# A change to a kernel

A Trainium2 kernel in Tile for eight cores. Each change is traced through the code before it is run; then its result is given, and at the end why.

## The inputs

From the reference program:

~~~python
kernel_name = 'mk_cond_resid_d2_seqx_r4_c0d4d3'
_drawn_inputs = setup_float32
def setup_float32(seed: int=0):
    np.random.seed(seed)
    _w = jnp.asarray
    def _rec_inputs():
        import jax
        import jax.numpy as jnp
        _rk = jax.random.key(0)
        x = -0.0003929 + 0.9999 * jax.random.normal(jax.random.fold_in(_rk, 1), (64, 64, 256), jnp.float32)
        _lenS = 64 - jax.random.randint(jax.random.fold_in(_rk, 7), (64,), 0, max(1, 64 // 4) + 1, jnp.int32)
        _lenS2 = 64 - jax.random.randint(jax.random.fold_in(_rk, 8), (64,), 0, max(1, 64 // 4) + 1, jnp.int32)
        cond_1024 = 0.00782532 + 1.00527 * jax.random.normal(jax.random.fold_in(_rk, 11), (64, 256), jnp.float32)
        return (x, cond_1024)
    x, cond_1024 = _rec_inputs()
    def _L0_cond_setup():
        import jax, jax.numpy as jnp
        import numpy as np
        EPS = 1e-08
        key = jax.random.key(0)
        ks = jax.random.split(key, 8)
        B, S, D, H = (8, 512, 256, 256)
        scale = 1.0 / np.sqrt(D)
        return {'input_seq': jax.random.normal(ks[0], (B, S, D), dtype=jnp.float32), 'initial_hidden': jax.random.normal(ks[1], (B, H), dtype=jnp.float32), 'W_f': jax.random.normal(ks[2], (H, D), dtype=jnp.float32) * scale, 'b_f': jnp.zeros((H,), dtype=jnp.float32), 'W_i': jax.random.normal(ks[3], (H, D), dtype=jnp.float32) * scale, 'b_i': jnp.zeros((H,), dtype=jnp.float32), 'W_h': jax.random.normal(ks[4], (H, D), dtype=jnp.float32) * scale, 'b_h': jnp.zeros((H,), dtype=jnp.float32)}
    _L0_cond_all = _L0_cond_setup()
    _L0_cond_in = {k: v for k, v in _L0_cond_all.items() if k in ('W_f', 'b_f', 'W_i', 'b_i', 'W_h', 'b_h')}
    del _L0_cond_all
    def _L1_cond_setup():
        import jax, jax.numpy as jnp
        import numpy as np
        N, T, D, H = (128, 128, 256, 256)
        key = jax.random.key(0)
        k1, k2, k3, k4 = jax.random.split(key, 4)
        x = jax.random.normal(k1, (N, T, D), dtype=jnp.float32)
        h0 = jax.random.normal(k2, (N, H), dtype=jnp.float32)
        Wx = jax.random.normal(k3, (D, H), dtype=jnp.float32) / np.sqrt(D)
        Wh = jax.random.normal(k4, (H, H), dtype=jnp.float32) / np.sqrt(H)
        b = jnp.zeros((H,), dtype=jnp.float32)
        return {'x': x, 'h0': h0, 'Wx': Wx, 'Wh': Wh, 'b': b}
    _L1_cond_all = _L1_cond_setup()
    _L1_cond_in = {k: v for k, v in _L1_cond_all.items() if k in ('Wx', 'Wh', 'b')}
    del _L1_cond_all
    return {'x': x, 'cond_1024': cond_1024, 'L0_cond_W_f': _L0_cond_in['W_f'], 'L0_cond_b_f': _L0_cond_in['b_f'], 'L0_cond_W_i': _L0_cond_in['W_i'], 'L0_cond_b_i': _L0_cond_in['b_i'], 'L0_cond_W_h': _L0_cond_in['W_h'], 'L0_cond_b_h': _L0_cond_in['b_h'], 'L1_cond_Wx': _L1_cond_in['Wx'], 'L1_cond_Wh': _L1_cond_in['Wh'], 'L1_cond_b': _L1_cond_in['b']}
def setup_float32(seed=0):
    import zlib
    import numpy as np
    out = dict(_drawn_inputs(seed))
    spreads = {'L0_cond_b_f': (0.0, 0.8),
     'L0_cond_b_i': (0.0, 0.8),
     'L0_cond_b_h': (0.0, 0.8),
     'L1_cond_b': (0.0, 0.1)}
    factors = {}
    for name, (base, spread) in spreads.items():
        noise = np.random.default_rng([zlib.crc32(name.encode()), seed]).standard_normal(out[name].shape)
        drawn = base * np.exp(spread * noise) if base else spread * noise
        out[name] = jnp.asarray(drawn.astype(out[name].dtype))
    for name, factor in factors.items():
        out[name] = (out[name] * factor).astype(out[name].dtype)
    return out
def setup_inputs():
    return {k: jnp.asarray(v).astype(jnp.bfloat16) for k, v in setup_float32(0).items()}
~~~

## The kernel

This version passes the check below.

~~~python
import concourse.bass as bass
import concourse.tile as tile
from concourse import mybir
BF = mybir.dt.bfloat16
F32 = mybir.dt.float32
AF = mybir.ActivationFunctionType
OP = mybir.AluOpType
ET = mybir.EngineType
EPS = 1e-8
SC = 2.0 ** 104
B = 8
CHUNKS = [(0, 4), (4, 8), (8, 16), (16, 32), (32, 48), (48, 64)]
OUTS = [(0, 16), (16, 32), (32, 48), (48, 60), (60, 64)]
def input_shard_spec():
    c = ("core_a", "core_b", "hbm")
    return {"x": (c, None, None), "cond_1024": (c, None)}
def flat(t):
    return t.rearrange("p a b -> p (a b)")
def kernel(tc, ins, outs):
    nc = tc.nc
    out = outs[0]
    x, cond = ins["x"], ins["cond_1024"]
    groups = [list(range(8))]
    with (
        tc.sbuf_pool(name="sb", bufs=1) as sb,
        tc.psum_pool(name="pxp", bufs=2) as pxp,
        tc.psum_pool(name="pw", bufs=4) as pw,
        tc.manual_schedule(engines={ET.PE, ET.Activation}),
    ):
        T = lambda shape, dt, name: sb.tile(shape, dt, name=name)
        x_n = T([128, 4, 256], BF, "x_n")
        w_n = {g: T([128, 2, 256], BF, "wn_" + g) for g in "fih"}
        wx, wh = T([128, 2, 256], BF, "wx"), T([128, 2, 256], BF, "wh")
        cnd = T([8, 256], BF, "cnd")
        bias = T([128, 128], BF, "bias")
        def ldw(eng, dst, name):
            eng.dma_start(out=dst[:], in_=ins[name][:, :].rearrange("(c p) d -> p c d", p=128))
        nc.sync.dma_start(out=x_n[:, 0, :], in_=x[:, 0:16, :])
        ldw(nc.scalar, w_n["f"], "L0_cond_W_f")
        nc.gpsimd.memset(bias[:], 0.0)
        ldw(nc.gpsimd, w_n["i"], "L0_cond_W_i")
        for q in (3, 2, 1):
            nc.sync.dma_start(out=x_n[:, q, :], in_=x[:, q * 16:(q + 1) * 16, :])
        for i, n in enumerate(("L0_cond_b_f", "L0_cond_b_i", "L0_cond_b_h", "L1_cond_b")):
            nc.gpsimd.dma_start(out=bias[2 * i:2 * i + 2, :], in_=ins[n][:].rearrange("(c p) -> c p", p=128))
        ldw(nc.scalar, w_n["h"], "L0_cond_W_h")
        nc.gpsimd.dma_start(out=cnd[:], in_=cond[:, :])
        ldw(nc.scalar, wx, "L1_cond_Wx")
        ldw(nc.sync, wh, "L1_cond_Wh")
        warm = T([128, 512], BF, "warm")
        nc.vector.memset(warm[:], 0.0)
        ident = T([128, 128], BF, "ident")
        nc.vector.memset(ident[:], 1.0)
        nc.gpsimd.affine_select(out=ident[:], in_=ident[:], compare_op=OP.is_equal, fill=0.0, base=0,
                                pattern=[[-1, 128]], channel_multiplier=1)
        sel = T([128, 8, 128], BF, "sel")
        nc.vector.memset(sel[:], 1.0)
        nc.gpsimd.affine_select(out=sel[:], in_=sel[:], compare_op=OP.is_equal, fill=0.0, base=0,
                                pattern=[[-1, 8], [0, 128]], channel_multiplier=1)
        selv = sel[:].rearrange("p g t -> p (g t)")
        gpad, dg, pg = (T([128, 145], F32, n) for n in ("gpad", "dg", "pg"))
        nc.gpsimd.memset(gpad[:], 0.0)
        nc.gpsimd.memset(dg[:], 0.0)
        nc.gpsimd.memset(dg[:, 9::9], 1.0)
        ck = []
        for i, (t0, t1) in enumerate(CHUNKS):
            n = t1 - t0
            w = n + 1
            d = {"af": T([128, 16 * w + 1], F32, f"af{i}"), "df": T([128, 16, w], F32, f"df{i}"),
                 "wp": T([128, 16, w], F32, f"wp{i}"), "w": w}
            same = [e for e in ck if e["w"] == w]
            if same:
                d["dr"], d["mk"] = same[0]["dr"], same[0]["mk"]
            else:
                d["dr"], d["mk"] = T([128, 16 * w + 1], F32, f"dr{i}"), T([128, 16, w], F32, f"mk{i}")
                nc.gpsimd.memset(d["dr"][:], 0.0)
                nc.gpsimd.memset(d["dr"][:, w::w], 1.0)
                nc.gpsimd.memset(d["mk"][:], 1.0)
                nc.gpsimd.memset(d["mk"][:, :, 0], 0.0)
            nc.gpsimd.memset(d["df"][:, :, 1:], 0.0)
            nc.gpsimd.memset(d["af"][:, 0::w], 0.0)
            nc.gpsimd.memset(d["wp"][:, :, 0], 0.0)
            ck.append(d)
        wps = pw.tile([128, 512], F32, name="wps", tag="w")
        for i in range(5):
            nc.tensor.matmul(wps[:], warm[:, 0:128], warm[:], start=True, stop=True, skip_group_check=True)
        xT = T([128, 4, 2, 128], BF, "xT")
        wT = {}
        def tx(q):
            ps = pw.tile([128, 2, 128], BF, name="xT_ps", tag="w")
            for dc in range(2):
                nc.tensor.transpose(ps[:, dc, :], x_n[:, q, dc * 128:(dc + 1) * 128], ident[:])
            nc.vector.tensor_copy(xT[:, q], ps[:])
        def tw(g, eng):
            ps = pw.tile([128, 2, 256], BF, name="wT_ps", tag="w")
            for hc in range(2):
                for dc in range(2):
                    nc.tensor.transpose(ps[:, dc, hc * 128:(hc + 1) * 128], w_n[g][:, hc, dc * 128:(dc + 1) * 128], ident[:])
            wT[g] = T([128, 2, 256], BF, "wT_" + g)
            if eng is nc.scalar:
                nc.scalar.copy(wT[g][:], ps[:])
            else:
                eng.tensor_copy(wT[g][:], ps[:])
        s_all, n_all = T([128, 16, 64], F32, "s_all"), T([128, 16, 64], F32, "n_all")
        m2, n2 = T([128, 16, 32], F32, "m2"), T([128, 16, 32], F32, "n2")
        m4, n4 = T([128, 16, 16], F32, "m4"), T([128, 16, 16], F32, "n4")
        sg, c_sb = {}, T([128, 16, 64], F32, "c_sb")
        def gates(q):
            gps = pw.tile([128, 4, 128], F32, name="gps", tag="w")
            nc.tensor.matmul(gps[:].rearrange("p a b -> p (a b)"), bias[:], selv[:, 0:512], start=True, stop=False, skip_group_check=True)
            for gi, g in enumerate("fi"):
                for hc in range(2):
                    for dc in range(2):
                        nc.tensor.matmul(gps[:, gi * 2 + hc, :], wT[g][:, dc, hc * 128:(hc + 1) * 128], xT[:, q, dc, :], start=False, stop=(dc == 1), skip_group_check=True)
            sg[q] = T([128, 512], F32, f"sg{q}")
            nc.scalar.activation(sg[q][:], flat(gps[:]), AF.Sigmoid)
            sv, nv = s_all[:, :, q * 16:(q + 1) * 16], n_all[:, :, q * 16:(q + 1) * 16]
            fg, ig = sg[q][:, 0:256].rearrange("p (s t) -> p s t", t=16), sg[q][:, 256:512].rearrange("p (s t) -> p s t", t=16)
            nc.vector.scalar_tensor_tensor(sv, ig, EPS, fg, OP.add, OP.add)
            nc.vector.scalar_tensor_tensor(nv, sv, EPS, fg, OP.mult, OP.add)
            for src, d2, d4 in ((sv, m2, m4), (nv, n2, n4)):
                a2 = d2[:, :, q * 8:(q + 1) * 8]
                nc.gpsimd.tensor_tensor(a2, src[:, :, 0::2], src[:, :, 1::2], OP.mult)
                nc.gpsimd.tensor_tensor(d4[:, :, q * 4:(q + 1) * 4], a2[:, :, 0::2], a2[:, :, 1::2], OP.mult)
        def cand(q):
            cp = pw.tile([128, 2, 128], F32, name="cp", tag="w")
            nc.tensor.matmul(flat(cp[:]), bias[:], selv[:, 512:768], start=True, stop=False, skip_group_check=True)
            for hc in range(2):
                for dc in range(2):
                    nc.tensor.matmul(cp[:, hc, :], wT["h"][:, dc, hc * 128:(hc + 1) * 128], xT[:, q, dc, :], start=False, stop=(dc == 1), skip_group_check=True)
            nc.scalar.copy(c_sb[:, :, q * 16:(q + 1) * 16], cp[:].rearrange("p a (b t) -> p (a b) t", t=16))
        tx(0)
        tw("f", nc.scalar)
        tw("i", nc.vector)
        gates(0)
        for q in (3, 2, 1):
            tx(q)
            gates(q)
        h0_ps = pw.tile([128, 2, 8], BF, name="h0_ps", tag="w")
        for c in range(2):
            nc.tensor.transpose(h0_ps[:, c, :], cnd[:, c * 128:(c + 1) * 128], ident[0:8, 0:8])
        h0 = T([128, 2, 8], BF, "h0")
        nc.scalar.copy(h0[:], h0_ps[:])
        tw("h", nc.scalar)
        for q in range(4):
            cand(q)
        xTs = xT[:].rearrange("p q c (b t) -> p q (c b) t", t=16)
        x1 = T([128, 2, 64, 8], BF, "x1")
        H = T([128, 2, 64, 8], BF, "H")
        x1v = x1[:].rearrange("p c t b -> p c b t")
        carry = {"c": flat(h0[:]), "s": None}
        def pre(i):
            t0, t1 = CHUNKS[i]
            n, q, o = t1 - t0, t0 // 16, t0 % 16
            d = ck[i]
            w = d["w"]
            ig = sg[q][:, 256:512].rearrange("p (s t) -> p s t", t=16)[:, :, o:o + n]
            r = T([128, 16, n], F32, f"r{i}")
            nc.vector.reciprocal(r[:], s_all[:, :, t0:t1])
            af3 = d["af"][:, 0:16 * w].rearrange("p (s w) -> p s w", w=w)
            nc.gpsimd.tensor_tensor(af3[:, :, 1:], n_all[:, :, t0:t1], r[:], OP.mult)
            v = T([128, 16, n], F32, f"v{i}")
            nc.gpsimd.tensor_tensor(v[:], ig, r[:], OP.mult)
            nc.gpsimd.tensor_tensor(v[:], v[:], c_sb[:, :, t0:t1], OP.mult)
            pk = T([128, 16 * w + 1], F32, f"pk{i}")
            nc.vector.tensor_tensor_scan(pk[:, 16 * w:0:-1], d["af"][:, 16 * w:0:-1], d["dr"][:, 16 * w:0:-1], 0.0, OP.mult, OP.add)
            nc.gpsimd.tensor_copy(d["df"][:, :, 0], carry["c"])
            ch = T([128, 16, w], F32, f"ch{i}")
            nc.vector.tensor_tensor_scan(flat(ch[:]), d["af"][:, 0:16 * w], flat(d["df"][:]), 0.0, OP.mult, OP.add)
            carry["c"] = ch[:, :, n]
            pk3 = pk[:, 0:16 * w].rearrange("p (s w) -> p s w", w=w)
            eng = nc.vector if i == 0 else nc.gpsimd
            eng.tensor_tensor(d["wp"][:, :, 1:], v[:], pk3[:, :, 1:], OP.mult)
            cw = T([128, 16, w], F32, f"cw{i}")
            nc.vector.tensor_tensor_scan(flat(cw[:]), flat(d["mk"][:]), flat(d["wp"][:]), 0.0, OP.mult, OP.add)
            xc = T([128, 16, n], F32, f"xc{i}")
            nc.gpsimd.tensor_tensor(xc[:], ch[:, :, 1:], xTs[:, q, :, o:o + n], OP.add)
            d.update(cw=cw, xc=xc)
        pgv = pg[:, 1:145].rearrange("p (s e) -> p s e", e=9)
        PGI = {4: 0, 8: 1, 16: 2, 32: 4, 48: 6, 64: 8}
        def post(i):
            t0, t1 = CHUNKS[i]
            n = t1 - t0
            d = ck[i]
            e = PGI[t1]
            hs = T([128, 16, n], F32, f"hs{i}")
            nc.vector.tensor_tensor(hs[:], d["cw"][:, :, 1:], pgv[:, :, e:e + 1].to_broadcast([128, 16, n]), OP.mult)
            xc = d["xc"]
            if carry["s"] is not None:
                nc.gpsimd.tensor_tensor(xc[:], xc[:], carry["s"].to_broadcast([128, 16, n]), OP.add)
            nc.vector.tensor_tensor(x1v[:, :, :, t0:t1], hs[:].rearrange("p (c b) t -> p c b t", b=8), xc[:].rearrange("p (c b) t -> p c b t", b=8), OP.add)
            cs = T([128, 16, 1], F32, f"cs{i}")
            if carry["s"] is None:
                carry["s"] = hs[:, :, n - 1:n]
            else:
                nc.gpsimd.tensor_tensor(cs[:], carry["s"], hs[:, :, n - 1:n], OP.add)
                carry["s"] = cs[:]
        pre(0)
        m8, n8 = T([128, 16, 8], F32, "m8"), T([128, 16, 8], F32, "n8")
        for d4, d8 in ((m4, m8), (n4, n8)):
            nc.gpsimd.tensor_copy(d8[:, :, 0:1], d4[:, :, 1:2])
            nc.vector.scalar_tensor_tensor(d8[:, :, 1:8], d4[:, :, 2::2], SC, d4[:, :, 3::2], OP.mult, OP.mult)
        nc.vector.reciprocal(m8[:], m8[:])
        nc.vector.tensor_tensor(gpad[:, 0:144].rearrange("p (s e) -> p s e", e=9)[:, :, 1:], n8[:], m8[:], OP.mult)
        nc.vector.tensor_tensor_scan(pg[:, 144:0:-1], gpad[:, 144:0:-1], dg[:, 144:0:-1], 0.0, OP.mult, OP.add)
        post(0)
        xps = {}
        def xp_mm(i, j):
            t0, t1 = CHUNKS[i]
            n = t1 - t0
            xps[i, j] = pxp.tile([128, n, 8], F32, name=f"xp{j}", tag=f"xp{j}")
            of = xps[i, j][:].rearrange("p t b -> p (t b)")
            nc.tensor.matmul(of, bias[:], sel[:, 6 + j, 0:n * 8], start=True, stop=False, skip_group_check=True)
            for k in range(2):
                nc.tensor.matmul(of, wx[:, k, j * 128:(j + 1) * 128], x1[:, k, t0:t1, :].rearrange("p t b -> p (t b)"), start=False, stop=False, skip_group_check=True)
        prev = [h0[:, 0, :], h0[:, 1, :]]
        fill = {}
        for i, (t0, t1) in enumerate(CHUNKS[1:], 1):
            fill.setdefault(t0 - 2, []).append(lambda i=i: xp_mm(i, 0))
            fill.setdefault(t0 - 1, []).append(lambda i=i: xp_mm(i, 1))
        xp_mm(0, 0)
        xp_mm(0, 1)
        evs = [T([64, u1 - u0, 256], BF, f"ev{i}") for i, (u0, u1) in enumerate(OUTS)]
        cctx = tc.collective(replica_groups=groups, shared_outs=[e[:] for e in evs], sems=len(OUTS))
        cc = cctx.__enter__()
        ops = {}
        def out_mm(i, c, part):
            u0, u1 = OUTS[i]
            m = (u1 - u0) * 8
            if i not in ops:
                ops[i] = pw.tile([128, 256], F32, name="op", tag="w")
            src = (x1, H)[part]
            nc.tensor.matmul(ops[i][0:m, c * 128:(c + 1) * 128], src[:, c, u0:u1, :].rearrange("p t b -> p (t b)"), ident[:], start=(part == 0 and c == 0), stop=(part == 1), skip_group_check=True)
        def send(i):
            u0, u1 = OUTS[i]
            m = (u1 - u0) * 8
            mine = T([m, 256], BF, f"mine{i}")
            nc.vector.tensor_copy(mine[:], ops[i][0:m, :])
            inc = cc.remote_dma_broadcast_einops(evs[i][:], mine[:], remote_sem=cc.sems[i], repeat="R (t b) f -> S (R b) t f", sizes={"b": 8})
            cc.wait_inc(cc.sems[i], inc, acquire=[evs[i][:]])
            nc.sync.dma_start(out=out[:, u0:u1, :], in_=evs[i][:])
        for i, (u0, u1) in enumerate(OUTS):
            a = min(u1 - 1, 62)
            fill.setdefault(a - 1, []).append(lambda i=i: (out_mm(i, 0, 0), out_mm(i, 1, 0)))
            fill.setdefault(u1, []).append(lambda i=i: (out_mm(i, 0, 1), out_mm(i, 1, 1), send(i)))
        nxt = 1
        for i, (t0, t1) in enumerate(CHUNKS):
            if i + 1 < len(CHUNKS):
                pre(i + 1)
                post(i + 1)
            for t in range(t0, t1):
                for j, k in ((0, 0), (0, 1), (1, 0), (1, 1)):
                    nc.tensor.matmul(xps[i, j][:, t - t0, :], wh[:, k, j * 128:(j + 1) * 128], prev[k], start=False, stop=(t == t1 - 1 and k == 1), skip_group_check=True)
                for j in range(2):
                    nc.scalar.activation(H[:, j, t, :], xps[i, j][:, t - t0, :], AF.Tanh)
                prev = [H[:, 0, t, :], H[:, 1, t, :]]
                for f in fill.get(t, ()):
                    f()
        for f in fill[64]:
            f()
        cctx.__exit__(None, None, None)
~~~

## The check

Each version is built for the chip and then run in the instruction-level simulator with its race detector on. The run must end, and the outputs must be finite and agree with the reference within bounds. A version can fail by a data race, a semaphore race, a deadlock, NaN or inf, wrong values, a read of memory that it has not written, or a refusal by the build. The simulator fills memory that was never written with NaN and refuses most reads of bytes that still belong to an earlier tile. Tile gives a tile its slot at its first write; tiles of one tag take their slots in the order in which the code first writes them, while other ready work may be reordered; a deadlock over slots is found when the kernel is built.

## Change 1, to the kernel above

~~~diff
--- before.py
+++ after.py
@@ -10,7 +10,8 @@
 SC = 2.0 ** 104
 B = 8
 CHUNKS = [(0, 4), (4, 8), (8, 16), (16, 32), (32, 48), (48, 64)]
-OUTS = [(0, 16), (16, 32), (32, 48), (48, 60), (60, 64)]
+OUTS = [(0, 16), (16, 32), (32, 48), (48, 58), (58, 62), (62, 64)]
+EARLY = 8
 def input_shard_spec():
     c = ("core_a", "core_b", "hbm")
     return {"x": (c, None, None), "cond_1024": (c, None)}
@@ -24,235 +25,262 @@
     with (
         tc.sbuf_pool(name="sb", bufs=1) as sb,
         tc.psum_pool(name="pxp", bufs=2) as pxp,
-        tc.psum_pool(name="pw", bufs=4) as pw,
-        tc.manual_schedule(engines={ET.PE, ET.Activation}),
+        tc.psum_pool(name="pw", bufs=2) as pw,
+        tc.psum_pool(name="pc", bufs=1) as pc,
+        tc.manual_schedule(engines={ET.PE, ET.Activation, ET.DVE, ET.Pool, ET.SP}),
     ):
         T = lambda shape, dt, name: sb.tile(shape, dt, name=name)
+        V, A, G, P = nc.vector, nc.scalar, nc.gpsimd, nc.tensor
+        def psx(shape, dt, name, tag):
+            return pxp.tile(shape, dt, name=name, tag=tag)
+        def mm(o, l, r, start, stop):
+            P.matmul(o, l, r, start=start, stop=stop, skip_group_check=True)
         x_n = T([128, 4, 256], BF, "x_n")
         w_n = {g: T([128, 2, 256], BF, "wn_" + g) for g in "fih"}
         wx, wh = T([128, 2, 256], BF, "wx"), T([128, 2, 256], BF, "wh")
         cnd = T([8, 256], BF, "cnd")
-        bias = T([128, 128], BF, "bias")
+        bA, bB = T([128, 128], BF, "bA"), T([128, 128], BF, "bB")
+        ident, warm = T([128, 128], BF, "ident"), T([128, 256], BF, "warm")
+        tiny = T([128, 1], F32, "tiny")
         def ldw(eng, dst, name):
             eng.dma_start(out=dst[:], in_=ins[name][:, :].rearrange("(c p) d -> p c d", p=128))
-        nc.sync.dma_start(out=x_n[:, 0, :], in_=x[:, 0:16, :])
-        ldw(nc.scalar, w_n["f"], "L0_cond_W_f")
-        nc.gpsimd.memset(bias[:], 0.0)
-        ldw(nc.gpsimd, w_n["i"], "L0_cond_W_i")
-        for q in (3, 2, 1):
-            nc.sync.dma_start(out=x_n[:, q, :], in_=x[:, q * 16:(q + 1) * 16, :])
-        for i, n in enumerate(("L0_cond_b_f", "L0_cond_b_i", "L0_cond_b_h", "L1_cond_b")):
-            nc.gpsimd.dma_start(out=bias[2 * i:2 * i + 2, :], in_=ins[n][:].rearrange("(c p) -> c p", p=128))
-        ldw(nc.scalar, w_n["h"], "L0_cond_W_h")
-        nc.gpsimd.dma_start(out=cnd[:], in_=cond[:, :])
-        ldw(nc.scalar, wx, "L1_cond_Wx")
+        def ldb(eng, dst, row, name):
+            eng.dma_start(out=dst[row:row + 2, :], in_=ins[name][:].rearrange("(c p) -> c p", p=128))
+        V.memset(ident[:], 1.0)
+        V.memset(bA[:], 0.0)
+        V.memset(warm[:], 0.0)
+        V.memset(tiny[:], 0.0)
+        V.memset(bB[:], 0.0)
+        ldw(G, w_n["i"], "L0_cond_W_i")
+        G.affine_select(out=ident[:], in_=ident[:], compare_op=OP.is_equal, fill=0.0, base=0,
+                        pattern=[[-1, 128]], channel_multiplier=1)
+        ldb(G, bA, 2, "L0_cond_b_i")
+        xr = x[:, :, :].rearrange("b (h q) d -> (b h) q d", q=4)
+        nc.sync.dma_start(out=x_n[:, 0:2, :], in_=xr[:, 0:2, :])
+        ldw(A, w_n["f"], "L0_cond_W_f")
+        nc.sync.dma_start(out=x_n[:, 2:4, :], in_=xr[:, 2:4, :])
+        ldb(A, bA, 0, "L0_cond_b_f")
+        ldw(nc.sync, w_n["h"], "L0_cond_W_h")
+        ldw(nc.sync, wx, "L1_cond_Wx")
         ldw(nc.sync, wh, "L1_cond_Wh")
-        warm = T([128, 512], BF, "warm")
-        nc.vector.memset(warm[:], 0.0)
-        ident = T([128, 128], BF, "ident")
-        nc.vector.memset(ident[:], 1.0)
-        nc.gpsimd.affine_select(out=ident[:], in_=ident[:], compare_op=OP.is_equal, fill=0.0, base=0,
-                                pattern=[[-1, 128]], channel_multiplier=1)
-        sel = T([128, 8, 128], BF, "sel")
-        nc.vector.memset(sel[:], 1.0)
-        nc.gpsimd.affine_select(out=sel[:], in_=sel[:], compare_op=OP.is_equal, fill=0.0, base=0,
-                                pattern=[[-1, 8], [0, 128]], channel_multiplier=1)
-        selv = sel[:].rearrange("p g t -> p (g t)")
+        ldb(G, bB, 0, "L0_cond_b_h")
+        G.dma_start(out=cnd[:], in_=cond[:, :])
+        ldb(G, bB, 2, "L1_cond_b")
+        A.activation(tiny[:], tiny[:], AF.Sigmoid)
         gpad, dg, pg = (T([128, 145], F32, n) for n in ("gpad", "dg", "pg"))
-        nc.gpsimd.memset(gpad[:], 0.0)
-        nc.gpsimd.memset(dg[:], 0.0)
-        nc.gpsimd.memset(dg[:, 9::9], 1.0)
-        ck = []
-        for i, (t0, t1) in enumerate(CHUNKS):
-            n = t1 - t0
-            w = n + 1
-            d = {"af": T([128, 16 * w + 1], F32, f"af{i}"), "df": T([128, 16, w], F32, f"df{i}"),
-                 "wp": T([128, 16, w], F32, f"wp{i}"), "w": w}
-            same = [e for e in ck if e["w"] == w]
-            if same:
-                d["dr"], d["mk"] = same[0]["dr"], same[0]["mk"]
-            else:
-                d["dr"], d["mk"] = T([128, 16 * w + 1], F32, f"dr{i}"), T([128, 16, w], F32, f"mk{i}")
-                nc.gpsimd.memset(d["dr"][:], 0.0)
-                nc.gpsimd.memset(d["dr"][:, w::w], 1.0)
-                nc.gpsimd.memset(d["mk"][:], 1.0)
-                nc.gpsimd.memset(d["mk"][:, :, 0], 0.0)
-            nc.gpsimd.memset(d["df"][:, :, 1:], 0.0)
-            nc.gpsimd.memset(d["af"][:, 0::w], 0.0)
-            nc.gpsimd.memset(d["wp"][:, :, 0], 0.0)
-            ck.append(d)
-        wps = pw.tile([128, 512], F32, name="wps", tag="w")
-        for i in range(5):
-            nc.tensor.matmul(wps[:], warm[:, 0:128], warm[:], start=True, stop=True, skip_group_check=True)
+        V.memset(gpad[:], 0.0)
+        V.memset(dg[:], 0.0)
+        V.memset(dg[:, 9::9], 1.0)
+        pads = {}
+        for w in sorted({t1 - t0 + 1 for t0, t1 in CHUNKS}):
+            eng = V if w < 17 else G
+            pads[w] = d = {"dr": T([128, 16 * w + 1], F32, f"dr{w}"), "mk": T([128, 16, w], F32, f"mk{w}"),
+                           "df": T([128, 16, w], F32, f"df{w}"), "af": T([128, 16 * w + 1], F32, f"af{w}"),
+                           "wp": T([128, 16, w], F32, f"wp{w}")}
+            eng.memset(d["dr"][:], 0.0)
+            eng.memset(d["mk"][:], 1.0)
+            eng.memset(d["mk"][:, :, 0], 0.0)
+            eng.memset(d["df"][:], 0.0)
+            eng.memset(d["af"][:, 0::w], 0.0)
+            eng.memset(d["wp"][:, :, 0], 0.0)
+        V.memset(pads[5]["dr"][:, 5::5], 1.0)
+        x1 = T([128, 2, 78, 8], BF, "x1")
+        H = T([128, 2, 78, 8], BF, "H")
+        G.memset(x1[:, :, 64:78, :], 0.0)
+        G.memset(H[:, :, 64:78, :], 0.0)
+        wps = pw.tile([128, 256], F32, name="wps", tag="w")
+        for i in range(9):
+            mm(wps[:], warm[:, 0:128], warm[:], True, True)
         xT = T([128, 4, 2, 128], BF, "xT")
         wT = {}
         def tx(q):
-            ps = pw.tile([128, 2, 128], BF, name="xT_ps", tag="w")
+            ps = psx([128, 2, 128], BF, "xT_ps", "xp1")
             for dc in range(2):
-                nc.tensor.transpose(ps[:, dc, :], x_n[:, q, dc * 128:(dc + 1) * 128], ident[:])
-            nc.vector.tensor_copy(xT[:, q], ps[:])
+                P.transpose(ps[:, dc, :], x_n[:, q, dc * 128:(dc + 1) * 128], ident[:])
+            V.tensor_copy(xT[:, q], ps[:])
         def tw(g, eng):
-            ps = pw.tile([128, 2, 256], BF, name="wT_ps", tag="w")
+            ps = psx([128, 2, 256], BF, "wT_ps", "xp0")
             for hc in range(2):
                 for dc in range(2):
-                    nc.tensor.transpose(ps[:, dc, hc * 128:(hc + 1) * 128], w_n[g][:, hc, dc * 128:(dc + 1) * 128], ident[:])
+                    P.transpose(ps[:, dc, hc * 128:(hc + 1) * 128], w_n[g][:, hc, dc * 128:(dc + 1) * 128], ident[:])
             wT[g] = T([128, 2, 256], BF, "wT_" + g)
-            if eng is nc.scalar:
-                nc.scalar.copy(wT[g][:], ps[:])
+            if eng is A:
+                A.copy(wT[g][:], ps[:])
             else:
                 eng.tensor_copy(wT[g][:], ps[:])
-        s_all, n_all = T([128, 16, 64], F32, "s_all"), T([128, 16, 64], F32, "n_all")
-        m2, n2 = T([128, 16, 32], F32, "m2"), T([128, 16, 32], F32, "n2")
+        def rows(g, n, rep):
+            return ident[:, g:g + n].unsqueeze(2).to_broadcast([128, n, rep])
+        s_all, n_all = T([128, 4, 256], F32, "s_all"), T([128, 4, 256], F32, "n_all")
+        sg = T([128, 4, 512], F32, "sg")
+        m2, n2 = T([128, 2, 256], F32, "m2"), T([128, 2, 256], F32, "n2")
         m4, n4 = T([128, 16, 16], F32, "m4"), T([128, 16, 16], F32, "n4")
-        sg, c_sb = {}, T([128, 16, 64], F32, "c_sb")
+        m8, n8 = T([128, 16, 8], F32, "m8"), T([128, 16, 8], F32, "n8")
         def gates(q):
             gps = pw.tile([128, 4, 128], F32, name="gps", tag="w")
-            nc.tensor.matmul(gps[:].rearrange("p a b -> p (a b)"), bias[:], selv[:, 0:512], start=True, stop=False, skip_group_check=True)
+            mm(gps[:], bA[:], rows(0, 4, 128), True, False)
             for gi, g in enumerate("fi"):
                 for hc in range(2):
                     for dc in range(2):
-                        nc.tensor.matmul(gps[:, gi * 2 + hc, :], wT[g][:, dc, hc * 128:(hc + 1) * 128], xT[:, q, dc, :], start=False, stop=(dc == 1), skip_group_check=True)
-            sg[q] = T([128, 512], F32, f"sg{q}")
-            nc.scalar.activation(sg[q][:], flat(gps[:]), AF.Sigmoid)
-            sv, nv = s_all[:, :, q * 16:(q + 1) * 16], n_all[:, :, q * 16:(q + 1) * 16]
-            fg, ig = sg[q][:, 0:256].rearrange("p (s t) -> p s t", t=16), sg[q][:, 256:512].rearrange("p (s t) -> p s t", t=16)
-            nc.vector.scalar_tensor_tensor(sv, ig, EPS, fg, OP.add, OP.add)
-            nc.vector.scalar_tensor_tensor(nv, sv, EPS, fg, OP.mult, OP.add)
-            for src, d2, d4 in ((sv, m2, m4), (nv, n2, n4)):
-                a2 = d2[:, :, q * 8:(q + 1) * 8]
-                nc.gpsimd.tensor_tensor(a2, src[:, :, 0::2], src[:, :, 1::2], OP.mult)
-                nc.gpsimd.tensor_tensor(d4[:, :, q * 4:(q + 1) * 4], a2[:, :, 0::2], a2[:, :, 1::2], OP.mult)
-        def cand(q):
-            cp = pw.tile([128, 2, 128], F32, name="cp", tag="w")
-            nc.tensor.matmul(flat(cp[:]), bias[:], selv[:, 512:768], start=True, stop=False, skip_group_check=True)
+                        mm(gps[:, gi * 2 + hc, :], wT[g][:, dc, hc * 128:(hc + 1) * 128], xT[:, q, dc, :], False, dc == 1)
+            A.activation(sg[:, q], flat(gps[:]), AF.Sigmoid)
+        def sn(q):
+            fg, ig = sg[:, q, 0:256], sg[:, q, 256:512]
+            V.scalar_tensor_tensor(s_all[:, q], ig, EPS, fg, OP.add, OP.add)
+            V.scalar_tensor_tensor(n_all[:, q], s_all[:, q], EPS, fg, OP.mult, OP.add)
+        def up(d4, d8):
+            G.tensor_copy(d8[:, :, 0:1], d4[:, :, 1:2])
+            V.scalar_tensor_tensor(d8[:, :, 1:8], d4[:, :, 2::2], SC, d4[:, :, 3::2], OP.mult, OP.mult)
+        tw("i", A)
+        tx(0)
+        tw("f", V)
+        tx(1)
+        gates(0)
+        tx(2)
+        gates(1)
+        tx(3)
+        sn(0)
+        tw("h", A)
+        gates(2)
+        sn(1)
+        G.tensor_tensor(n2[:, 0], n_all[:, 0], n_all[:, 1], OP.mult)
+        V.tensor_tensor(m2[:, 0], s_all[:, 0], s_all[:, 1], OP.mult)
+        gates(3)
+        sn(2)
+        sn(3)
+        G.tensor_tensor(n2[:, 1], n_all[:, 2], n_all[:, 3], OP.mult)
+        G.tensor_tensor(flat(n4[:]), n2[:, 0], n2[:, 1], OP.mult)
+        V.tensor_tensor(m2[:, 1], s_all[:, 2], s_all[:, 3], OP.mult)
+        V.tensor_tensor(flat(m4[:]), m2[:, 0], m2[:, 1], OP.mult)
+        cps = pc.tile([128, 4, 2, 128], F32, name="cps")
+        for qq in (0, 2):
+            mm(cps[:, qq:qq + 2].rearrange("p q c t -> p c q t"), bB[:], ident[:, 0:2].unsqueeze(2).unsqueeze(3).to_broadcast([128, 2, 2, 128]), True, False)
             for hc in range(2):
                 for dc in range(2):
-                    nc.tensor.matmul(cp[:, hc, :], wT["h"][:, dc, hc * 128:(hc + 1) * 128], xT[:, q, dc, :], start=False, stop=(dc == 1), skip_group_check=True)
-            nc.scalar.copy(c_sb[:, :, q * 16:(q + 1) * 16], cp[:].rearrange("p a (b t) -> p (a b) t", t=16))
-        tx(0)
-        tw("f", nc.scalar)
-        tw("i", nc.vector)
-        gates(0)
-        for q in (3, 2, 1):
-            tx(q)
-            gates(q)
-        h0_ps = pw.tile([128, 2, 8], BF, name="h0_ps", tag="w")
+                    mm(cps[:, qq:qq + 2, hc, :], wT["h"][:, dc, hc * 128:(hc + 1) * 128], xT[:, qq:qq + 2, dc, :], False, dc == 1)
+        h0_ps = psx([128, 2, 8], BF, "h0_ps", "xp1")
         for c in range(2):
-            nc.tensor.transpose(h0_ps[:, c, :], cnd[:, c * 128:(c + 1) * 128], ident[0:8, 0:8])
+            P.transpose(h0_ps[:, c, :], cnd[:, c * 128:(c + 1) * 128], ident[0:8, 0:8])
         h0 = T([128, 2, 8], BF, "h0")
-        nc.scalar.copy(h0[:], h0_ps[:])
-        tw("h", nc.scalar)
-        for q in range(4):
-            cand(q)
-        xTs = xT[:].rearrange("p q c (b t) -> p q (c b) t", t=16)
-        x1 = T([128, 2, 64, 8], BF, "x1")
-        H = T([128, 2, 64, 8], BF, "H")
+        A.copy(h0[:], h0_ps[:])
+        lr = T([128, 64, EARLY - 1], F32, "lr")
+        A.activation(lr[:], s_all[:].rearrange("p q (s h) -> p (q s) h", h=16)[:, :, 1:EARLY], AF.Ln)
+        A.activation(lr[:], lr[:], AF.Exp, scale=-1.0)
+        def tv(t, h0_, h1_):
+            return t.rearrange("p q (s h) -> p s h q", h=16)[:, :, h0_:h1_, :]
+        xTs = xT[:].rearrange("p q c t -> p q (c t)")
+        cpv = cps[:].rearrange("p q c t -> p q (c t)")
         x1v = x1[:].rearrange("p c t b -> p c b t")
-        carry = {"c": flat(h0[:]), "s": None}
-        def pre(i):
+        pgv = pg[:, 1:145].rearrange("p (s e) -> p s e", e=9)
+        PGI = {4: 0, 8: 1, 16: 2, 24: 3, 32: 4, 40: 5, 48: 6, 56: 7, 64: 8}
+        st = {"c": flat(h0[:]), "s": None}
+        def head(i):
             t0, t1 = CHUNKS[i]
-            n, q, o = t1 - t0, t0 // 16, t0 % 16
-            d = ck[i]
-            w = d["w"]
-            ig = sg[q][:, 256:512].rearrange("p (s t) -> p s t", t=16)[:, :, o:o + n]
-            r = T([128, 16, n], F32, f"r{i}")
-            nc.vector.reciprocal(r[:], s_all[:, :, t0:t1])
-            af3 = d["af"][:, 0:16 * w].rearrange("p (s w) -> p s w", w=w)
-            nc.gpsimd.tensor_tensor(af3[:, :, 1:], n_all[:, :, t0:t1], r[:], OP.mult)
+            n, a, b = t1 - t0, t0 // 4, t1 // 4
+            d = dict(pads[n + 1])
+            w = n + 1
+            v4 = lambda t: t[:].rearrange("p s (h q) -> p s h q", q=4)
+            if i == 0 or b > EARLY:
+                r = T([128, 16, n], F32, f"r{i}")
+                V.reciprocal(v4(r), tv(s_all[:], a, b))
+                rv = v4(r)
+            else:
+                rv = lr[:].rearrange("p (q s) h -> p s h q", q=4)[:, :, a - 1:b - 1, :]
+            af4 = d["af"][:, 0:16 * w].rearrange("p (s w) -> p s w", w=w)[:, :, 1:].rearrange("p s (h q) -> p s h q", q=4)
+            G.tensor_tensor(af4, tv(n_all[:], a, b), rv, OP.mult)
             v = T([128, 16, n], F32, f"v{i}")
-            nc.gpsimd.tensor_tensor(v[:], ig, r[:], OP.mult)
-            nc.gpsimd.tensor_tensor(v[:], v[:], c_sb[:, :, t0:t1], OP.mult)
+            G.tensor_tensor(v4(v), tv(sg[:, :, 256:512], a, b), rv, OP.mult)
+            G.tensor_copy(d["df"][:, :, 0], st["c"])
+            ch = T([128, 16, w], F32, f"ch{i}")
+            V.tensor_tensor_scan(flat(ch[:]), d["af"][:, 0:16 * w], flat(d["df"][:]), 0.0, OP.mult, OP.add)
+            st["c"] = ch[:, :, n]
+            V.tensor_tensor(v4(v), v4(v), tv(cpv, a, b), OP.mult)
+            xc = T([128, 16, n], F32, f"xc{i}")
+            G.tensor_tensor(v4(xc), ch[:, :, 1:].rearrange("p s (h q) -> p s h q", q=4), tv(xTs, a, b), OP.add)
             pk = T([128, 16 * w + 1], F32, f"pk{i}")
-            nc.vector.tensor_tensor_scan(pk[:, 16 * w:0:-1], d["af"][:, 16 * w:0:-1], d["dr"][:, 16 * w:0:-1], 0.0, OP.mult, OP.add)
-            nc.gpsimd.tensor_copy(d["df"][:, :, 0], carry["c"])
-            ch = T([128, 16, w], F32, f"ch{i}")
-            nc.vector.tensor_tensor_scan(flat(ch[:]), d["af"][:, 0:16 * w], flat(d["df"][:]), 0.0, OP.mult, OP.add)
-            carry["c"] = ch[:, :, n]
+            if i:
+                G.tensor_copy(d["dr"][:, w::w], pgv[:, :, PGI[t1]])
+            V.tensor_tensor_scan(pk[:, 16 * w:0:-1], d["af"][:, 16 * w:0:-1], d["dr"][:, 16 * w:0:-1], 0.0, OP.mult, OP.add)
             pk3 = pk[:, 0:16 * w].rearrange("p (s w) -> p s w", w=w)
-            eng = nc.vector if i == 0 else nc.gpsimd
-            eng.tensor_tensor(d["wp"][:, :, 1:], v[:], pk3[:, :, 1:], OP.mult)
+            V.tensor_tensor(d["wp"][:, :, 1:], v[:], pk3[:, :, 1:], OP.mult)
+            if i:
+                V.tensor_copy(d["wp"][:, :, 0], st["s"])
             cw = T([128, 16, w], F32, f"cw{i}")
-            nc.vector.tensor_tensor_scan(flat(cw[:]), flat(d["mk"][:]), flat(d["wp"][:]), 0.0, OP.mult, OP.add)
-            xc = T([128, 16, n], F32, f"xc{i}")
-            nc.gpsimd.tensor_tensor(xc[:], ch[:, :, 1:], xTs[:, q, :, o:o + n], OP.add)
-            d.update(cw=cw, xc=xc)
-        pgv = pg[:, 1:145].rearrange("p (s e) -> p s e", e=9)
-        PGI = {4: 0, 8: 1, 16: 2, 32: 4, 48: 6, 64: 8}
-        def post(i):
+            V.tensor_tensor_scan(flat(cw[:]), flat(d["mk"][:]), flat(d["wp"][:]), 0.0, OP.mult, OP.add)
+            return n, t0, t1, cw, xc
+        def tail(i, hd):
+            n, t0, t1, cw, xc = hd
+            hs = cw[:, :, 1:]
+            if i == 0:
+                h_ = T([128, 16, n], F32, "hs0")
+                V.tensor_tensor(h_[:], hs, pgv[:, :, 0:1].to_broadcast([128, 16, n]), OP.mult)
+                hs = h_[:]
+            st["s"] = hs[:, :, n - 1]
+            V.tensor_tensor(x1v[:, :, :, t0:t1], hs.rearrange("p (c b) t -> p c b t", b=8), xc[:].rearrange("p (c b) t -> p c b t", b=8), OP.add)
+        up(m4, m8)
+        V.reciprocal(m8[:], m8[:])
+        hd = head(0)
+        up(n4, n8)
+        V.tensor_tensor(gpad[:, 0:144].rearrange("p (s e) -> p s e", e=9)[:, :, 1:], n8[:], m8[:], OP.mult)
+        V.tensor_tensor_scan(pg[:, 144:0:-1], gpad[:, 144:0:-1], dg[:, 144:0:-1], 0.0, OP.mult, OP.add)
+        tail(0, hd)
+        xps = {}
+        def xp_bias(i, j):
             t0, t1 = CHUNKS[i]
-            n = t1 - t0
-            d = ck[i]
-            e = PGI[t1]
-            hs = T([128, 16, n], F32, f"hs{i}")
-            nc.vector.tensor_tensor(hs[:], d["cw"][:, :, 1:], pgv[:, :, e:e + 1].to_broadcast([128, 16, n]), OP.mult)
-            xc = d["xc"]
-            if carry["s"] is not None:
-                nc.gpsimd.tensor_tensor(xc[:], xc[:], carry["s"].to_broadcast([128, 16, n]), OP.add)
-            nc.vector.tensor_tensor(x1v[:, :, :, t0:t1], hs[:].rearrange("p (c b) t -> p c b t", b=8), xc[:].rearrange("p (c b) t -> p c b t", b=8), OP.add)
-            cs = T([128, 16, 1], F32, f"cs{i}")
-            if carry["s"] is None:
-                carry["s"] = hs[:, :, n - 1:n]
-            else:
-                nc.gpsimd.tensor_tensor(cs[:], carry["s"], hs[:, :, n - 1:n], OP.add)
-                carry["s"] = cs[:]
-        pre(0)
-        m8, n8 = T([128, 16, 8], F32, "m8"), T([128, 16, 8], F32, "n8")
-        for d4, d8 in ((m4, m8), (n4, n8)):
-            nc.gpsimd.tensor_copy(d8[:, :, 0:1], d4[:, :, 1:2])
-            nc.vector.scalar_tensor_tensor(d8[:, :, 1:8], d4[:, :, 2::2], SC, d4[:, :, 3::2], OP.mult, OP.mult)
-        nc.vector.reciprocal(m8[:], m8[:])
-        nc.vector.tensor_tensor(gpad[:, 0:144].rearrange("p (s e) -> p s e", e=9)[:, :, 1:], n8[:], m8[:], OP.mult)
-        nc.vector.tensor_tensor_scan(pg[:, 144:0:-1], gpad[:, 144:0:-1], dg[:, 144:0:-1], 0.0, OP.mult, OP.add)
-        post(0)
-        xps = {}
-        def xp_mm(i, j):
+            xps[i, j] = psx([128, t1 - t0, 8], F32, f"xp{j}", f"xp{j}")
+            mm(flat(xps[i, j][:]), bB[:], ident[:, 2 + j:3 + j].to_broadcast([128, (t1 - t0) * 8]), True, False)
+        def xp_mm(i, j, k):
             t0, t1 = CHUNKS[i]
-            n = t1 - t0
-            xps[i, j] = pxp.tile([128, n, 8], F32, name=f"xp{j}", tag=f"xp{j}")
-            of = xps[i, j][:].rearrange("p t b -> p (t b)")
-            nc.tensor.matmul(of, bias[:], sel[:, 6 + j, 0:n * 8], start=True, stop=False, skip_group_check=True)
-            for k in range(2):
-                nc.tensor.matmul(of, wx[:, k, j * 128:(j + 1) * 128], x1[:, k, t0:t1, :].rearrange("p t b -> p (t b)"), start=False, stop=False, skip_group_check=True)
+            mm(flat(xps[i, j][:]), wx[:, k, j * 128:(j + 1) * 128], flat(x1[:, k, t0:t1, :]), False, False)
         prev = [h0[:, 0, :], h0[:, 1, :]]
         fill = {}
+        def at(t, f, *a):
+            fill.setdefault(t, []).append(lambda: f(*a))
         for i, (t0, t1) in enumerate(CHUNKS[1:], 1):
-            fill.setdefault(t0 - 2, []).append(lambda i=i: xp_mm(i, 0))
-            fill.setdefault(t0 - 1, []).append(lambda i=i: xp_mm(i, 1))
-        xp_mm(0, 0)
-        xp_mm(0, 1)
+            at(t0 - 3, xp_bias, i, 0)
+            at(t0 - 3, xp_bias, i, 1)
+            for k in range(2):
+                at(t0 - 2, xp_mm, i, 0, k)
+                at(t0 - 1, xp_mm, i, 1, k)
+        for j in range(2):
+            xp_bias(0, j)
+        for j in range(2):
+            for k in range(2):
+                xp_mm(0, j, k)
         evs = [T([64, u1 - u0, 256], BF, f"ev{i}") for i, (u0, u1) in enumerate(OUTS)]
         cctx = tc.collective(replica_groups=groups, shared_outs=[e[:] for e in evs], sems=len(OUTS))
-        cc = cctx.__enter__()
         ops = {}
         def out_mm(i, c, part):
             u0, u1 = OUTS[i]
-            m = (u1 - u0) * 8
             if i not in ops:
                 ops[i] = pw.tile([128, 256], F32, name="op", tag="w")
             src = (x1, H)[part]
-            nc.tensor.matmul(ops[i][0:m, c * 128:(c + 1) * 128], src[:, c, u0:u1, :].rearrange("p t b -> p (t b)"), ident[:], start=(part == 0 and c == 0), stop=(part == 1), skip_group_check=True)
+            mm(ops[i][:, c * 128:(c + 1) * 128], flat(src[:, c, u0:u0 + 16, :]), ident[:], part == 0 and c == 0, part == 1)
         def send(i):
             u0, u1 = OUTS[i]
             m = (u1 - u0) * 8
             mine = T([m, 256], BF, f"mine{i}")
-            nc.vector.tensor_copy(mine[:], ops[i][0:m, :])
+            V.tensor_copy(mine[:], ops[i][0:m, :])
             inc = cc.remote_dma_broadcast_einops(evs[i][:], mine[:], remote_sem=cc.sems[i], repeat="R (t b) f -> S (R b) t f", sizes={"b": 8})
             cc.wait_inc(cc.sems[i], inc, acquire=[evs[i][:]])
             nc.sync.dma_start(out=out[:, u0:u1, :], in_=evs[i][:])
         for i, (u0, u1) in enumerate(OUTS):
-            a = min(u1 - 1, 62)
-            fill.setdefault(a - 1, []).append(lambda i=i: (out_mm(i, 0, 0), out_mm(i, 1, 0)))
-            fill.setdefault(u1, []).append(lambda i=i: (out_mm(i, 0, 1), out_mm(i, 1, 1), send(i)))
-        nxt = 1
+            a = min(u1 + 1, 62)
+            at(a - 1, out_mm, i, 0, 0)
+            at(a, out_mm, i, 1, 0)
+            at(min(u1 + 2, 64), out_mm, i, 0, 1)
+            at(min(u1 + 3, 64), out_mm, i, 1, 1)
+            at(min(u1 + 3, 64), send, i)
+        cc = None
         for i, (t0, t1) in enumerate(CHUNKS):
             if i + 1 < len(CHUNKS):
-                pre(i + 1)
-                post(i + 1)
+                tail(i + 1, head(i + 1))
+            if i == 2:
+                cc = cctx.__enter__()
             for t in range(t0, t1):
                 for j, k in ((0, 0), (0, 1), (1, 0), (1, 1)):
-                    nc.tensor.matmul(xps[i, j][:, t - t0, :], wh[:, k, j * 128:(j + 1) * 128], prev[k], start=False, stop=(t == t1 - 1 and k == 1), skip_group_check=True)
+                    mm(xps[i, j][:, t - t0, :], wh[:, k, j * 128:(j + 1) * 128], prev[k], False, t == t1 - 1 and k == 1)
                 for j in range(2):
-                    nc.scalar.activation(H[:, j, t, :], xps[i, j][:, t - t0, :], AF.Tanh)
+                    A.activation(H[:, j, t, :], xps[i, j][:, t - t0, :], AF.Tanh)
                 prev = [H[:, 0, t, :], H[:, 1, t, :]]
                 for f in fill.get(t, ()):
                     f()
~~~

### Trace

1. The diff, in order.
 - OUTS now has six ranges, ending (48, 58), (58, 62), (62, 64); EARLY = 8 is new.
 - Pools: pw drops to 2 bufs, pc (1 buf, cps) is new, pxp's tags xp0/xp1 also hold the transposes. All five engines are in manual order.
 - Loads: x enters as (b h) q d. bias becomes bA and bB; sel becomes broadcast columns of ident.
 - Pads (dr, mk, df, af, wp) are shared by width w.
 - x1 and H grow to 78 steps, with memsets of 64:78.
 - gates/sn/up use q-major time; cps replaces c_sb; lr holds exp(-ln s).
 - head/tail replace pre/post and fold pg and the carry into the scans.
 - xp_bias is split from xp_mm; out_mm always takes 16 steps; the fill times move; the collective is entered at i == 2.

2. PSUM space. pxp has two tags of 2 slots, 4 banks. pw has 2. cps is 4*2*128*4 = 4096 bytes, 2 banks. The total is 8 of 8. Each bias matmul into `cps[:, qq:qq + 2]` covers 2048 bytes, one bank, so the one-bank rule of the Trainium skill's PSUM page holds.

3. Do the broadcast bias operands select the right rows? `rows(0, 4, 128)` gives rhs[k, g, t] = ident[k, g], hence bA row g: 0,1 are b_f and 2,3 are b_i. In cps, columns 0 and 1 take b_h from bB, with output order c, q, t on both sides. `ident[:, 2 + j:3 + j]` takes L1_cond_b from rows 2,3. The remaining rows are zeroed by memsets before the DMAs. This closes.

4. Time layout. Partition (b h) with q inside means t = 4h + q. s_all[:, q] is (s h) with s = (hc b), and `tv` yields s, h, q. n4 and m4 are products over q, one per h, which is what `up` consumes. Head i=1 has a=1, b=2 and reads lr index 0, which was filled from h=1. Head 3 has a=4, b=8 and reads 3:7, the last of 7. Heads 4 and 5 have b = 12 and 16 and use the reciprocal. Indices agree.

5. Scans. For w=5, dr[:, 5::5] is 1.0 for chunk 0, then pg for chunk 1, written after chunk 0's scan has read it, in a tracked tile. For i > 0 pk carries pg, wp column 0 holds st["s"], and mk column 0 is zero, so cw starts at the carry and its later columns are the finished sums. Chunk 0 multiplies by pg in tail. pk[:, 0] is unwritten, but `pk3[:, :, 1:]` starts at index 1. Widths 5, 9 and 17 all have memsets of dr, mk, df, af column 0 and wp column 0. The values match the former algebra.

6. Engine legality. Pool's inputs, among them n_all, sg, lr or r, ch and xT, are all SBUF. cps is read by `V.tensor_tensor(v4(v), v4(v), tv(cpv, a, b), OP.mult)`, one PSUM input on VectorE. Patterns have at most three free dimensions. This closes.

7. Slots in order. xp0 takes wT i, f, h; the third waits for A's copy of i, earlier on A's queue. xp1 takes four xT_ps and then h0_ps, drained by V or A copies already in order. For w: wps, four gps, then the ops. gates(2) waits for the sigmoid of gates(0), which precedes everything A needs afterwards. No cycle appears.

8. xp tiles. Chunk 1's bias is at t=1, with mms at 2 and 3; chunk 2's bias is at t=5, after chunk 0's last read at t=3. Chunk 5's bias is at t=45, when chunk 3 has ended. x1 for chunk i+1 is produced before chunk i's loop. This closes.

9. op slots at the end. i=2 sends at t=51. i=3 opens at 58 and sends at 61. fill[61] was appended in order of i: out_mm(3, 1, 1) and send(3), then out_mm(4, 0, 0) and out_mm(5, 0, 0). Op 5 reuses the slot that send(3)'s copy frees. Two live tiles suffice, so no deadlock.

10. The collective enters before t=8 and the first send is at t=19, so cc is set. sems=6 matches six sends. The internals of the collective calls are not printed.

11. out_mm reads `src[:, c, u0:u0 + 16, :]` whatever u1 is. Are those 16 steps written at each call?
 - Part 0 reads x1. For i=0 at t=16, steps 0:16 are ready. For i=3 at t=58, 48:64 come from tail(5), issued before t=32. For i=4 and 5 the ranges 58:74 and 62:78 end in the zeroed padding. This closes.
 - Part 1 reads H. i=0 at t=18 reads 0:16, i=1 at t=34 reads 16:32, i=2 at t=50 reads 32:48; all written. i=4 and i=5 run at 64, after H[63], and the padding is zeroed.
 - i=3: u0=48, u1=58. `at(min(u1 + 2, 64), out_mm, i, 0, 1)` gives t=60, and the read is H[:, 0, 48:64, :]. The fills at t=60 run after the activation for step 60, so only steps through 60 exist.

12. Who writes H steps 61, 62 and 63 before that matmul? The only other write is `G.memset(H[:, :, 64:78, :], 0.0)`, which begins at 64. The activations of steps 61 to 63 come later in program order, and step 61's recurrence follows this matmul on the PE queue. H is a bufs=1 tile with no earlier content of its own. So H[:, 0, 61:64, :], 24 columns of the stationary operand, is unwritten on every schedule. out_mm(3, 1, 1) at t=61 repeats it with steps 62 and 63 of half 1.

13. Does it harm the output? Stationary column m feeds output row m only. Steps 61:64 give rows 104 to 127, while send(3) copies rows 0:80. The values that leave are therefore correct, and NaN stays in unread PSUM rows. The check, however, names a read of memory the kernel has not written as a failure, and the simulator fills such bytes with NaN.

14. Weighing. Everything else closes: layout, scans, slots and banks. The certain fault is the read of H[:, 0, 61:64, :] at t=60 by the matmul for OUTS (48, 58). It should be reported as a read of unwritten memory; a NaN found on the way is the second wording. Only if unused NaN rows are ignored would the version pass.

Verdict before the run: it reads memory that it has not written, or goes out of bounds (chance of passing: 13 in 100).

### Result

The version read memory that it had not written, or went out of bounds.

~~~text
concourse.bass_interp.WorkerFailure: Worker process crashed during simulation: 2 (exit code 1), 3 (exit code 1), 4 (exit code 1), 5 (exit code 1), 6 (exit code 1), 7 (exit code 1), 8 (exit code 1)
Worker 2 raised RuntimeError: Attempt to read data for sbuf tensor H_180 (id: 37) accessed memory that's partially uninitialized
(The other workers' errors are in this exception's `raised`, and on stderr.)
~~~

## Trying a fix

Steps 11 and 12 found this fault. The message's partially uninitialized SBUF tensor `H_180` fits the 16-step read H[:, 0, 48:64, :] at t=60, before steps 61 to 63 exist. The repair must give those steps defined bytes while keeping the full-width matmul.

~~~diff
--- before.py
+++ after.py
@@ -88,5 +88,5 @@
         H = T([128, 2, 78, 8], BF, "H")
         G.memset(x1[:, :, 64:78, :], 0.0)
-        G.memset(H[:, :, 64:78, :], 0.0)
+        G.memset(H[:, :, 61:78, :], 0.0)
         wps = pw.tile([128, 256], F32, name="wps", tag="w")
         for i in range(9):
~~~

The zeros now cover steps 61 to 63 in both halves, so the reads at t=60 and t=61 find written bytes, and rows 104 to 127 stay unsent. The later tanh writes gain a tracked order after the memset and the reads; the matmuls already precede them on TensorE, so no cycle arises. Space and increments are unchanged. A second fault in the six sends or the late collective entry could still appear. Chance of passing: 85 in 100.

The patched version passed the check.

The run confirms the cure in the simulator; the patched version was not run on a chip. The read keeps its sixteen steps and now finds zeros. No part of the change is given up. The forecast's "gain a tracked order after the memset and the reads" is half wrong: the failing version already ordered those writes after the reads. Nor do the matmuls precede the tanh writes "on TensorE": those writes run on ScalarE, and what the matmuls precede on TensorE is the recurrence matmuls of the later steps. The patch only satisfies the check: the added zeros reach only rows that `send` does not copy, so what is sent is the same with and without them. Ending the operand at `u1` and the output at row 80 for (48, 58) would also serve, at the cost of full width.

## Why change 1 failed

The bytes of a plain matmul's operand count as read even where their results are dropped; the check names a read of memory that the kernel has not written as a failure, and the message shows that the simulator refuses it here. Before the change `src[:, c, u0:u1, :]` ended at `u1`, and its H part ran at `u1` or after the loop.

On a chip the stale columns of the stationary operand reach only output rows 104 to 127, as the matmul formula `lhsT.T @ rhs` of the Trainium skill's TensorE page gives. `ops[i][0:m, :]` copies 80 rows, so no sent value changes.

The trace in hindsight. The verdict before the run was right. Steps 11 and 12 decide the case and hold; the 24 columns and rows 104 to 127 recount correctly. The result settles the doubt of step 14 whether rows that nobody copies would be let through: the simulator refuses the read itself. The collective's internals, which step 10 left open, did not bear on this result, and the patched version passed with the same six sends and late entry.

To carry over. When a change widens an operand to a fixed length, check at each call's place in the loop that the whole window has been written, including the part whose results are discarded; padding past the buffer's end does not cover steps that are merely not yet computed.
